# Two gated cross-attention layers, each followed by top-k routed expert networks

A Trainium2 kernel in raw Bass, and a series of changes to it. Each change is traced through the code, then its result is given.

The kernel runs attention and then experts for each of two layers over 64 batches, and a last phase adds the gathered expert outputs to `x_all` and stores them. In attention Pool, PE, ACT and DVE walk the same steps `(r, b)`, one batch per step, while the router work of each four-batch block is spread over later steps by `due`. PE does the transposes and matmuls into PSUM, ACT evacuates PSUM and normalises the rows again for sorting, DVE does statistics, softmax and routing, and Pool finishes the variances and issues the indirect DMAs to `xs` and from `ys`. Counting semaphores, shared between the layers, order these engines inside a phase. Between phases Pool, PE, ACT and DVE each drain and increment `phase_end`.

## The inputs

The reference program's inputs, by name, type and shape:

~~~text
x: float32 [64, 128, 128]
ctx_1024: float32 [64, 77, 128]
mask_Bx1xSxS2_if1: int32 [64, 1, 128, 77]
mask_BxS2_ff1: float32 [64, 77]
g_xattn: float32 [2]
g_ffn: float32 [2]
L0_xattn_Wv: float32 [128, 128]
L0_xattn_Wk: float32 [128, 128]
L0_xattn_Wq: float32 [128, 128]
L0_xattn_Wo: float32 [128, 128]
L0_xattn_bo: float32 [128]
L0_ffn_router_w: float32 [128, 8]
L0_ffn_up_w: float32 [8, 128, 512]
L0_ffn_down_w: float32 [8, 512, 128]
L1_xattn_Wq: float32 [128, 128]
L1_xattn_bq: float32 [128]
L1_xattn_Wk: float32 [128, 128]
L1_xattn_bk: float32 [128]
L1_xattn_Wv: float32 [128, 128]
L1_xattn_bv: float32 [128]
L1_xattn_Wo: float32 [128, 128]
L1_xattn_bo: float32 [128]
L1_ffn_rw1: float32 [128, 512]
L1_ffn_rb1: float32 [512]
L1_ffn_rw2: float32 [512, 8]
L1_ffn_rb2: float32 [8]
L1_ffn_W1: float32 [8, 128, 512]
L1_ffn_b1: float32 [8, 512]
L1_ffn_W2: float32 [8, 512, 128]
L1_ffn_b2: float32 [8, 128]
~~~

## The kernel

This version passes the check below. Parts that the changes do not touch are left out, as marked.

~~~python
from contextlib import ExitStack
import numpy as np
import concourse.bass as bass
from concourse import mybir
F32 = mybir.dt.float32
F16 = mybir.dt.float16
BF16 = mybir.dt.bfloat16
I32 = mybir.dt.int32
ALU = mybir.AluOpType
ACT = mybir.ActivationFunctionType
AX = mybir.AxisListType.X
B, S, D = 64, 128, 128
K2 = 77
H, HD = 16, 8
G = 4
E, HID = 8, 512
C = HID // 128
TB = 4
NBLK = B // TB
TOK = TB * S
TOPK = (4, 2)
CAP = B * S + TOK
TILES = tuple(-(-(k * B * S // TOK + E - 1) // 2) * 2 for k in TOPK)
MAXT = max(TILES)
FREE = 320
INV = 1.0 / np.sqrt(np.float32(HD))
PEN0 = float(-1e20 * INV)
FMIN = float(np.finfo(np.float32).min)
EPS = 1e-5
BQ, BK, BV, BO1, BO0, B2, RB2 = 0, 512, 1024, 1152, 1280, 1408, 1408 + E * D
NBIAS = RB2 + E
C_ID, C_NQ, C_NK, C_SEL, C_UP, C_LOW, C_HALF, C_EPS = 0, 128, 129, 130, 133, 197, 261, 265
C_TRI = C_EPS + TB
C_K = C_TRI + 128
C_J = C_K + TOPK[0] * E
C_TAU = C_J + B * S // TOK
C_ROW0 = C_TAU + MAXT
NCONST = C_ROW0 + E
def wait(eng, sem, value):
    if isinstance(value, int) and value <= 0:
        return
    eng.wait_ge(sem, value)
def loaded(i, p):
    return 8 * (i - p) + 16
def flamingo(nc, x, ctx_in, mask0, mask1, gates_in, consts, wq, wk, wv, wo, biases, small, weights, out, xs, ys):
    with ExitStack() as ctx:
        def sb(name, shape, dt):
            return ctx.enter_context(nc.sbuf_tensor(name, shape, dt))
        def sem(name):
            return ctx.enter_context(nc.semaphore(name))
        made = {}
        def shared_sem(name):
            if name not in made:
                made[name] = sem(name)
            return made[name]
# ... lines 56 to 95 left out
        NP, NPT = H * K2, H * 128
# ... lines 97 to 128 left out
        idx_f = sb("idx_f", [128, TB, TOPK[0]], F32)
        idx4 = sb("idx4", [128, TB, TOPK[0]], I32)
        row_all = sb("row_all", [128, B, TOPK[0]], F32)
        idx_all = sb("idx_all", [128, B, TOPK[0]], I32)
        y_off = wide[:, 11 * TOK + 2 * MAXT * E:11 * TOK + 2 * MAXT * E + B * TOPK[0]].rearrange("p (b k) -> p b k", b=B)
        stat_all = sb("stat_all", [128, B, 2], F32)
        xc4 = sb("xc4", [128, TB, D], F32)
        junk = sb("junk", [128, 1], F32)
        spare = sb("spare", [128, 10], F32)
        idx_g = sb("idx_g", [128, 8 // min(TOPK), TOPK[0]], I32)
        gk_all = sb("gk_all", [128, B, TOPK[0]], F32)
        t_cnt = sb("t_cnt", [128, E], F32)
        t_gt = sb("t_gt", [128, E, B * S // TOK], F32)
        t_n = sb("t_n", [128, E], F32)
        t_low = sb("t_low", [1, E, E], F32)
        t_first = sb("t_first", [1, E], F32)
        t_last = sb("t_last", [1, 1], F32)
        t_tau = sb("t_tau", [1, MAXT], F32)
        t_ge, t_mul = (wide[0:1, at:at + MAXT * E].rearrange("p (t e) -> p t e", e=E) for at in (11 * TOK, 11 * TOK + MAXT * E))
# ... lines 148 to 152 left out
        ps_s = ctx.enter_context(nc.psum_tensor("ps_s", [128, 4, 512], F32))
        ps_a = ctx.enter_context(nc.psum_tensor("ps_a", [128, 512], F32))
        ps_b = ctx.enter_context(nc.psum_tensor("ps_b", [128, 512], F32))
        ps_6 = ctx.enter_context(nc.psum_tensor("ps_6", [128, 512], F32))
        ps_7 = ctx.enter_context(nc.psum_tensor("ps_7", [128, 512], F32))
        ident = cst[:, C_ID:C_ID + 128]
        def carry_waits(k):
            nc.gpsimd.tensor_tensor(spare[:, k:k + 1], cst[:, C_EPS:C_EPS + 1], cst[:, C_EPS:C_EPS + 1], ALU.add)
        names = ("setup_ld", "w_ld", "pen_ld", "const_ok", "bias_ok", "split_ok", "pen_moved", "rsplit_ok",
# ... lines 162 to 175 left out
        NLD = 16 * 9
# ... lines 177 to 182 left out
        def setup_pool(pool):
            nc.gpsimd.memset(v_s[:, :, :, :], 0.0).then_inc(m["setup_chain"], 1)
            nc.gpsimd.memset(ones_all[:, :], 0.0).then_inc(m["setup_chain"], 1)
            nc.gpsimd.memset(pen1[:, :, :], 0.0).then_inc(m["const_ok"], 1)
            nc.gpsimd.memset(full_bf[:, :], 1.0).then_inc(m["const_ok"], 1)
            nc.gpsimd.memset(sel_bf[:, TB, :], 0.0).then_inc(m["const_ok"], 1)
            pool.wait_ge(m["setup_chain"], 2)
# ... lines 190 to 194 left out
        def setup_act(act):
            act.wait_ge(m["setup_ld"], NLD)
            nc.scalar.activation(tg[:, :], tg[:, :], ACT.Tanh).then_inc(m["const_ok"], 1)
# ... lines 198 to 203 left out
        def setup_dve(dve):
            count = [0]
            chain_sem = m["bias_ok"]
            def chain(ins):
                count[0] += 1
                ins.then_inc(chain_sem, 1)
                dve.wait_ge(chain_sem, count[0])
            dve.wait_ge(m["setup_ld"], NLD)
            nc.vector.tensor_scalar(wq_s[:, :, :, :], wq_s[:, :, :, :], float(INV), None, ALU.mult).then_inc(m["const_ok"], 1)
            v, part, kept = bias_f[:, 0], bias_f[:, 1], bias_f[:, 2]
            sel = cst[0:3, C_SEL:C_SEL + 3]
# ... lines 215 to 230 left out
        BIAS_STEPS = 8 + 2 + 5 + 1 + 6
        NCONST_OK = 9
# ... lines 233 to 237 left out
        def attention(layer):
            o = layer * B
            n = ("x_ld0", "x_ld1", "ctx_ld0", "ctx_ld1", "mask_ld0", "mask_ld1", "pen", "st1", "st2", "st3", "st4", "xn", "xct", "xct_ev", "q", "q_hi", "q_st",
                 "kv", "v_ev", "k_hi", "k_st", "s", "mx", "sd", "p", "pt0", "pt1", "pt2", "pt3", "pe0", "pe1", "pe2", "pe3",
                 "u", "u_ev", "ut", "rden", "an", "a_t", "at_ev", "o", "x_new")
            s = {k: shared_sem("a_" + k) for k in n}
            neg_q, neg_k = cst[:, C_NQ:C_NQ + 1], cst[:, C_NK:C_NK + 1]
            K = TOPK[layer]
            CHAIN = 13 if layer else 9
            SORT = 13 if layer else 11
            PLACE = 14 if layer else 11
            rn = ("st", "st2", "st3", "st4", "xn", "xt", "hi", "lo", "hid", "h_ev", "h_hi", "h_lo", "l", "lg", "lmax", "sub", "exp",
                  "cmp", "cmq", "cms", "rank", "sel", "prod", "sum", "rec", "gate", "pos", "pos_ev", "end", "is_k", "pick", "idx_f", "idx", "gk", "xsc", "stat", "centred", "sorted",
                  "idx_g", "combined", "g_ld0", "g_ld1", "w_ld", "w_hi", "w_lo")
            z = {k: shared_sem("r_" + k) for k in rn}
            OR = layer * NBLK
            def xct_of(i):
                return i + 1
            def on(i):
                return not isinstance(i, int) or o <= i < o + B
            def block_on(r):
                return not isinstance(r, int) or OR <= r < OR + NBLK
            def due(r, b, step):
                return b == step % TB and block_on(r - step // TB)
            def sorted_count(R):
                return 16 * TB * (K * (R - OR) + layer * TOPK[0] * NBLK)
            def token_rows(R, b):
                return x_all[:, bass.ds((R - OR) * TB + b, 1), :].rearrange("s b d -> s (b d)")
            def steps(eng, f):
                for r in (0, 1, 2):
                    for b in range(TB):
# ... lines 269 to 275 left out
            def load(sp, i, p):
                if layer == 0:
                    wait(sp, s["st1"], i - 1)
                    sp.dma_start(x_all[:, bass.ds(i - o, 1), :], x[bass.ds(i - o, 1), :, :].rearrange("b s d -> s b d")).then_inc(s[f"x_ld{p}"], 16)
                wait(sp, s["xct"], xct_of(i - 2))
                sp.dma_start(ctx_s[:, p, :], ctx_in[bass.ds(i - o, 1), :, :].rearrange("b s d -> s (b d)")).then_inc(s[f"ctx_ld{p}"], 16)
# ... lines 282 to 284 left out
            def sp_prog(sp):
                if layer == 0:
                    setup_sp(sp)
                else:
                    sp.wait_ge(m["phase_end"], 2 * 4)
                load(sp, o, 0)
                load(sp, o + 1, 1)
                if layer == 0:
                    pen_sp(sp)
                with sp.Fori(o + 2, o + B - 1, 2) as i:
                    load(sp, i, 0)
                    load(sp, i + 1, 1)
            def pool_batch(pool, i, p):
                if layer == 0:
                    wait(pool, s[f"mask_ld{p}"], loaded(i, p))
                    wait(pool, s["s"], i - 1)
                wait(pool, s["st2"], i + 1)
                nc.gpsimd.tensor_tensor(rstd[:, p, :], mv[:, p, 1:2], cst[:, C_EPS:C_EPS + 1], ALU.add).then_inc(s["st3"], 1)
                if layer == 0:
                    nc.gpsimd.tensor_scalar(pen0[:, p, :], mask_s[:, p, :], 0, PEN0, ALU.is_equal, ALU.mult).then_inc(s["pen"], 1)
                wait(pool, s["st3"], i + 1)
                nc.gpsimd.tensor_tensor(rstd[:, p, :], rstd[:, p, :], cst[:, C_HALF:C_HALF + 1], ALU.pow).then_inc(s["st4"], 1)
            def pool_step(pool, r, b):
                i = r * TB + b
                if b == 2 and block_on(r - 1):
                    R = r - 1
                    pool.wait_ge(z["st2"], R + 1)
                    nc.gpsimd.tensor_tensor(rs4[:, :, 0], mv4[:, :, 1], cst[:, C_EPS:C_EPS + TB], ALU.add).then_inc(z["st3"], 1)
                    pool.wait_ge(z["st3"], R + 1)
                    nc.gpsimd.tensor_tensor(rs4[:, :, 0], rs4[:, :, 0], cst[:, C_HALF:C_HALF + TB], ALU.pow).then_inc(z["st4"], 1)
                if on(i + 2):
                    pool_batch(pool, i + 2, b % 2)
                if layer and on(i + 4):
                    gather(pool, i + 4, b % 2)
                for b_ in range(TB):
                    step = PLACE + (0 if layer else b_)
                    if due(r, b, step):
                        R = r - step // TB
                        if b_ == 0:
                            pool.wait_ge(z["xsc"], R + 1)
                            pool.wait_ge(z["idx"], R + 1)
                            carry_waits(6 + R % 4 if isinstance(R, int) else 1)
                        for k in range(K):
                            nc.gpsimd.indirect_dma_start(xs, bass.IndirectOffsetOnAxis(ap=idx4[:, b_, k:k + 1], axis=0),
                                                         xsc[:, b_, :], None).then_inc(z["sorted"], 16)
            def gather(pool, j, p):
                wait(pool, z["combined"], TOPK[0] * (j - o - 1))
                carry_waits(2)
                nc.gpsimd.tensor_copy(idx_g[:, p:p + 1, :], idx_all[:, bass.ds(j - o, 1), :]).then_inc(z["idx_g"], 1)
                pool.wait_ge(z["idx_g"], j - o + 1)
                carry_waits(3)
                for k in range(TOPK[0]):
                    nc.gpsimd.indirect_dma_start(yg[:, p * TOPK[0] + k, :], None, ys,
                                                 bass.IndirectOffsetOnAxis(ap=idx_g[:, p, k:k + 1], axis=0)).then_inc(z[f"g_ld{p}"], 16)
            def pool_prog(pool):
                if layer == 0:
                    setup_pool(pool)
                else:
                    pool.wait_ge(m["phase_end"], 2 * 4)
                    pool.wait_ge(shared_sem("f_y_st"), 16 * TILES[0])
                    for j in range(4):
                        gather(pool, o + j, j % 2)
                pool_batch(pool, o, 0)
                pool_batch(pool, o + 1, 1)
                steps(pool, pool_step)
                phase_end(pool)
            def next_transposes(pe, i, p):
                pe.wait_ge(s["xn"], i + 1)
                pe.wait_ge(s[f"ctx_ld{p}"], loaded(i, p))
                nc.tensor.transpose(ps_7[:, 0:128], xn[:, p, :], ident)
# ... lines 355 to 360 left out
            def token_transposes(pe, R):
                pe.wait_ge(z["xn"], R + 1)
                for b in range(TB):
                    mm = nc.tensor.transpose(ps_a[:, b * 128:(b + 1) * 128], xn4[:, b, :], ident)
                mm.then_inc(z["xt"], 1)
# ... lines 366 to 396 left out
            def pe_step(pe, r, b):
# ... lines 398 to 470 left out
                for b_ in range(TB):
                    step = 9 + b_ if layer else 8
                    if due(r, b, step):
                        R = r - step // TB
# ... lines 475 to 477 left out
                if on(i):
# ... lines 479 to 481 left out
                    if due(r, b, CHAIN):
                        pe.wait_ge(z["lg"], r - CHAIN // TB + 1)
                    for j in range(4):
                        o_ = ps_s[:, j, 0:G * K2].rearrange("q (g k) -> q g k", g=G)
# ... lines 486 to 501 left out
            def pe_prog(pe):
# ... lines 503 to 506 left out
                else:
                    pe.wait_ge(m["pen_moved"], 48)
                    pe.wait_ge(m["phase_end"], 2 * 4)
                next_transposes(pe, o, 0).then_inc(s["xct"], 1)
                steps(pe, pe_step)
                phase_end(pe)
            def evacuate_transposes(act, i, p):
                act.wait_ge(s["xct"], xct_of(i))
                nc.scalar.activation(xc_t[:, p, :], ps_7[:, 0:128 + K2], ACT.Copy).then_inc(s["xct_ev"], 1)
            def router_relu(act, R, b):
                act.wait_ge(z["hid"], R * TB - o + b + 1)
                wait(act, z["h_lo"], R * TB - o + b)
                wait(act, z["l"], R * TB + b)
                for c in range(C):
                    ins = nc.scalar.activation(h32[:, c, 0:128], ps_b[:, c * 128:(c + 1) * 128], ACT.Relu, bias=rb1_f[:, c:c + 1])
                ins.then_inc(z["h_ev"], 1)
                act.wait_ge(z["h_ev"], R * TB - o + b + 1)
                nc.scalar.activation(hr_hl[:, 0], h32[:, :, 0:128], ACT.Copy).then_inc(z["h_hi"], 1)
            def load_weights(act, r):
                act.dma_start(stage[:, :], weights[layer, bass.ds(r - OR, 1), :, :].rearrange("e d n -> d (e n)")).then_inc(z["w_ld"], 16)
            def normalise_again(act, R):
                act.wait_ge(z["stat"], R + 1)
                wait(act, z["sorted"], sorted_count(R))
                for b_ in range(TB):
                    ins = nc.scalar.activation(xc4[:, b_, :], token_rows(R, b_), ACT.Identity,
                                               bias=stat_all[:, bass.ds((R - OR) * TB + b_, 1), 0:1].rearrange("p b k -> p (b k)"))
                ins.then_inc(z["centred"], 1)
                act.wait_ge(z["centred"], R + 1)
                for b_ in range(TB):
                    ins = nc.scalar.activation(xsc[:, b_, :], xc4[:, b_, :], ACT.Copy,
                                               scale=stat_all[:, bass.ds((R - OR) * TB + b_, 1), 1:2].rearrange("p b k -> p (b k)"))
                ins.then_inc(z["xsc"], 1)
            def act_step(act, r, b):
                i = r * TB + b
                if b == 0 and block_on(r):
                    act.wait_ge(z["w_ld"], 16 * (r + 1))
                    nc.scalar.activation(w_hl[:, 0, bass.ds(r - OR, 1), :].rearrange("d e n -> d (e n)"), stage[:, :], ACT.Copy).then_inc(z["w_hi"], 1)
                if b == 2 and block_on(r) and block_on(r + 1):
                    act.wait_ge(z["w_lo"], r + 1)
# ... lines 546 to 548 left out
                def evacuate(j):
                    act.wait_ge(s[f"pt{j}"], t + 1)
                    ps = (ps_a, ps_b)[j % 2]
                    nc.scalar.activation(pt_s[:, j, :, :].rearrange("k g q -> k (g q)"), ps[0:K2, :], ACT.Copy).then_inc(s[f"pe{j}"], 1)
                if due(r, b, 8):
                    act.wait_ge(z["xt"], r - 1)
                    nc.scalar.activation(xt_hl[:, 0, :], ps_a[:, :], ACT.Copy).then_inc(z["hi"], 1)
                if on(i):
                    act.wait_ge(s["q"], i + 1)
                    wait(act, s["q_st"], i)
                    nc.scalar.activation(q_hi[:, :, :].rearrange("p g q -> p (g q)"), ps_6[:, :], ACT.Copy).then_inc(s["q_hi"], 1)
                if on(t):
                    evacuate(0)
                    evacuate(1)
                if on(w):
                    act.wait_ge(s["a_t"], w + 1)
                    nc.scalar.activation(at[:, :], ps_7[:, 0:128], ACT.Copy).then_inc(s["at_ev"], 1)
                if on(t):
                    evacuate(2)
                    evacuate(3)
                if due(r, b, SORT):
                    normalise_again(act, r - SORT // TB)
                if on(i):
                    act.wait_ge(s["kv"], i + 1)
                    nc.scalar.activation(v_s[:, b, :, 0:HD], ps_6[0:K2, G * K2:G * K2 + 128].rearrange("k (h d) -> k h d", h=H),
                                         ACT.Copy).then_inc(s["v_ev"], 1)
                    wait(act, s["k_st"], i)
                    nc.scalar.activation(k_hi[:, :, :].rearrange("p g k -> p (g k)"), ps_6[:, 0:G * K2], ACT.Copy).then_inc(s["k_hi"], 1)
                if on(t):
                    act.wait_ge(s["u"], t + 1)
                    nc.scalar.activation(u_s[:, :, :].rearrange("p g q -> p (g q)"), ps_a[:, :], ACT.Copy).then_inc(s["u_ev"], 1)
                if on(i + 1):
                    evacuate_transposes(act, i + 1, 1 - p)
# ... lines 582 to 589 left out
                if due(r, b, CHAIN):
                    act.wait_ge(z["sub"], r - CHAIN // TB + 1)
                    nc.scalar.activation(lg[:, :, :], lg[:, :, :], ACT.Exp).then_inc(z["exp"], 1)
            def act_prog(act):
# ... lines 594 to 596 left out
                else:
                    act.wait_ge(m["phase_end"], 2 * 4)
                load_weights(act, OR)
                evacuate_transposes(act, o, 0)
                steps(act, act_step)
                phase_end(act)
            def norm_stats(dve, i, p):
# ... lines 604 to 606 left out
                elif isinstance(i, int):
                    dve.wait_ge(z["combined"], TOPK[0] * (i - o + 1))
                if isinstance(i, int):
                    wait(dve, s["xn"], i - 1)
                nc.vector.bn_stats(stats[:, p, :], xb).then_inc(s["st1"], 1)
            def norm_aggregate(p):
                nc.vector.bn_aggr(mv[:, p, :], stats[:, p, :]).then_inc(s["st2"], 1)
            def normalise(dve, i, p, n):
# ... lines 615 to 617 left out
                nc.vector.tensor_scalar(xn[:, p, :], x_all[:, bass.ds(i - o, 1), :].rearrange("s b d -> s (b d)"), mv[:, p, 0:1], rstd[:, p, :],
                                        ALU.subtract, ALU.mult).then_inc(s["xn"], 1)
            def router_logits_out(dve, R):
                dve.wait_ge(z["l"], R * TB + TB)
                nc.vector.tensor_copy(lg[:, :, :].rearrange("p b e -> p (b e)"), ps_s[:, 0, FREE + 128:FREE + 128 + TB * E]).then_inc(z["lg"], 1)
            def router_pick(dve, R):
                dve.wait_ge(z["lg"], R + 1)
                mine = lg[:, :, :].unsqueeze(3).broadcast_to([128, TB, E, E])
                other = lg[:, :, :].unsqueeze(2).broadcast_to([128, TB, E, E])
                nc.vector.tensor_tensor(cmp_a[:, :, :, :], other, mine, ALU.is_gt)
                nc.vector.tensor_tensor(cmp_b[:, :, :, :], other, mine, ALU.is_equal).then_inc(z["cmp"], 1)
                nc.vector.tensor_reduce(lmax[:, :], lg[:, :, :], AX, ALU.max).then_inc(z["lmax"], 1)
                dve.wait_ge(z["lmax"], R + 1)
                nc.vector.tensor_tensor(lg[:, :, :], lg[:, :, :], lmax[:, :].unsqueeze(2).broadcast_to([128, TB, E]), ALU.subtract).then_inc(z["sub"], 1)
                dve.wait_ge(z["cmp"], R + 1)
                low = cst[:, C_LOW:C_LOW + E * E].rearrange("p (a b) -> p a b", a=E).unsqueeze(1).broadcast_to([128, TB, E, E])
                nc.vector.tensor_tensor(cmp_b[:, :, :, :], cmp_b[:, :, :, :], low, ALU.mult).then_inc(z["cmq"], 1)
                dve.wait_ge(z["cmq"], R + 1)
                nc.vector.tensor_tensor(cmp_a[:, :, :, :], cmp_a[:, :, :, :], cmp_b[:, :, :, :], ALU.add).then_inc(z["cms"], 1)
                dve.wait_ge(z["cms"], R + 1)
                nc.vector.tensor_reduce(rank[:, :, :], cmp_a[:, :, :, :], AX, ALU.add).then_inc(z["rank"], 1)
                dve.wait_ge(z["rank"], R + 1)
                nc.vector.tensor_scalar(sel_bf[:, 0:TB, :], rank[:, :, :], float(K), None, ALU.is_lt).then_inc(z["sel"], 1)
            def router_gates(dve, R):
                dve.wait_ge(z["sel"], R + 1)
                dve.wait_ge(z["exp"], R + 1)
                nc.vector.tensor_tensor(lg[:, :, :], lg[:, :, :], sel_bf[:, 0:TB, :], ALU.mult).then_inc(z["prod"], 1)
                dve.wait_ge(z["prod"], R + 1)
                nc.vector.tensor_reduce(lsum[:, :], lg[:, :, :], AX, ALU.add).then_inc(z["sum"], 1)
                dve.wait_ge(z["sum"], R + 1)
                nc.vector.reciprocal(lsum[:, :], lsum[:, :]).then_inc(z["rec"], 1)
                dve.wait_ge(z["rec"], R + 1)
                nc.vector.scalar_tensor_tensor(gate[:, :, :], lg[:, :, :], tg[:, 2 + layer:3 + layer],
                                               lsum[:, :].unsqueeze(2).broadcast_to([128, TB, E]), ALU.mult, ALU.mult).then_inc(z["gate"], 1)
# ... lines 652 to 658 left out
            def token_rows_and_gates(dve, R):
                shape = [128, TB, K, E]
                of_k = is_k[:, :, 0:K, :]
                nc.vector.tensor_tensor(of_k, rank[:, :, :].unsqueeze(2).broadcast_to(shape),
                                        cst[:, C_K:C_K + K * E].rearrange("p (k e) -> p k e", k=K).unsqueeze(1).broadcast_to(shape),
                                        ALU.is_equal).then_inc(z["is_k"], 1)
                dve.wait_ge(z["is_k"], R + 1)
                dve.wait_ge(z["end"], R + 1)
                dve.wait_ge(z["gate"], R + 1)
                nc.vector.tensor_tensor(pick[:, :, 0:K, :], of_k, pos[:, :, :].unsqueeze(2).broadcast_to(shape), ALU.mult)
                nc.vector.tensor_tensor(pick2[:, :, 0:K, :], of_k, gate[:, :, :].unsqueeze(2).broadcast_to(shape), ALU.mult).then_inc(z["pick"], 1)
                dve.wait_ge(z["pick"], R + 1)
                nc.vector.tensor_reduce(idx_f[:, :, 0:K], pick[:, :, 0:K, :], AX, ALU.add).then_inc(z["idx_f"], 1)
                nc.vector.tensor_reduce(gk_all[:, bass.ds((R - OR) * TB, TB), 0:K], pick2[:, :, 0:K, :], AX, ALU.add).then_inc(z["gk"], 1)
                dve.wait_ge(z["idx_f"], R + 1)
                wait(dve, z["sorted"], sorted_count(R))
                nc.vector.tensor_copy(row_all[:, bass.ds((R - OR) * TB, TB), 0:K], idx_f[:, :, 0:K])
                nc.vector.tensor_copy(idx4[:, :, 0:K], idx_f[:, :, 0:K]).then_inc(z["idx"], 1)
            def combine(dve, j, p, ks=range(TOPK[0])):
                xb = x_all[:, bass.ds(j - o, 1), :].rearrange("s b d -> s (b d)")
                for k in ks:
                    if k == 0:
                        dve.wait_ge(z[f"g_ld{p}"], 8 * TOPK[0] * (j - o - p) + 16 * TOPK[0])
                    wait(dve, z["combined"], TOPK[0] * (j - o) + k)
                    nc.vector.scalar_tensor_tensor(xb, yg[:, p * TOPK[0] + k, :], gk_all[:, bass.ds(j - o, 1), k:k + 1].rearrange("s b k -> s (b k)"),
                                                   xb, ALU.mult, ALU.add).then_inc(z["combined"], 1)
            def router_split(dve, R, b):
                dve.wait_ge(z["h_hi"], R * TB - o + b + 1)
                nc.vector.tensor_tensor(hr_hl[:, 1], h32[:, :, 0:128], hr_hl[:, 0], ALU.subtract).then_inc(z["h_lo"], 1)
            def dve_step(dve, r, b):
# ... lines 689 to 699 left out
                if on(w):
# ... lines 701 to 704 left out
                    nc.vector.tensor_tensor(an[:, :, :], ut[:, :, 0:HD], rden[:, :].unsqueeze(2).broadcast_to([128, H, HD]),
                                            ALU.mult).then_inc(s["an"], 1)
                if due(r, b, 8):
                    dve.wait_ge(z["hi"], r - 1)
                    nc.vector.tensor_tensor(xt_hl[:, 1, :], ps_a[:, :], xt_hl[:, 0, :], ALU.subtract).then_inc(z["lo"], 1)
                if on(i):
                    wait(dve, s["xn"], i + 1)
                    if layer and on(i + 2):
                        dve.wait_ge(z["combined"], TOPK[0] * (i - o + 3))
                    dve.wait_ge(s["q_hi"], i + 1)
                    nc.vector.scalar_tensor_tensor(q_st[:, :, :].rearrange("p g q -> p (g q)"), q_hi[:, :, :].rearrange("p g q -> p (g q)"), neg_q,
                                                   ps_6[:, :], ALU.mult, ALU.add).then_inc(s["q_st"], 1)
                if on(k):
                    dve.wait_ge(s["mx"], k + 1)
# ... lines 719 to 721 left out
                if on(w):
                    dve.wait_ge(s["o"], w + 1)
                    xb = x_all[:, bass.ds(w - o, 1), :].rearrange("s b d -> s (b d)")
                    nc.vector.scalar_tensor_tensor(xb, ps_7[:, 0:128], tg[:, layer:layer + 1], xb, ALU.mult, ALU.add).then_inc(s["x_new"], 1)
                if on(i + 2):
                    norm_stats(dve, i + 2, p)
                if due(r, b, 6):
                    dve.wait_ge(s["x_new"], w + 1)
                if on(i + 1):
                    normalise(dve, i + 1, 1 - p, i + 3 if on(i + 2) else 0)
                if on(i + 2):
                    norm_aggregate(p)
                if due(r, b, 6):
                    for b_ in range(TB):
                        ins = nc.vector.bn_stats(st4[:, b_, :], token_rows(r - 1, b_))
                    ins.then_inc(z["st"], 1)
                if layer and on(i + 3):
                    combine(dve, i + 3, 1 - p, (0,))
                if layer:
                    for b_ in range(TB):
                        if due(r, b, 9 + b_):
                            router_split(dve, r - (9 + b_) // TB, b_)
                if layer and on(i + 3):
                    combine(dve, i + 3, 1 - p, (1,))
                if on(i):
                    dve.wait_ge(s["k_hi"], i + 1)
                    nc.vector.scalar_tensor_tensor(k_st[:, :, :].rearrange("p g k -> p (g k)"), k_hi[:, :, :].rearrange("p g k -> p (g k)"), neg_k,
                                                   ps_6[:, 0:G * K2], ALU.mult, ALU.add).then_inc(s["k_st"], 1)
                if due(r, b, 6):
                    dve.wait_ge(z["st"], r)
                    nc.vector.memset(junk[:, :], 0.0)
                    for b_ in range(TB):
                        ins = nc.vector.bn_aggr(mv4[:, b_, :], st4[:, b_, :])
                    ins.then_inc(z["st2"], 1)
                if due(r, b, 7):
                    dve.wait_ge(z["st4"], r)
                    wait(dve, z["xt"], r - 1)
                    for b_ in range(TB):
                        ins = nc.vector.tensor_scalar(xn4[:, b_, :], token_rows(r - 1, b_), mv4[:, b_, 0:1], rs4[:, b_, :], ALU.subtract, ALU.mult)
                    ins.then_inc(z["xn"], 1)
                    of_block = stat_all[:, bass.ds((r - 1 - OR) * TB, TB), :]
                    nc.vector.tensor_scalar(of_block[:, :, 0:1], mv4[:, :, 0:1], -1.0, None, ALU.mult)
                    nc.vector.tensor_copy(of_block[:, :, 1:2], rs4[:, :, :]).then_inc(z["stat"], 1)
                if b == 1 and block_on(r):
                    dve.wait_ge(z["w_hi"], r + 1)
                    wt = w_hl[:, :, bass.ds(r - OR, 1), :].rearrange("d t e n -> d t (e n)")
                    nc.vector.tensor_tensor(wt[:, 1], stage[:, :], wt[:, 0], ALU.subtract).then_inc(z["w_lo"], 1)
                if layer and on(i + 3):
                    combine(dve, i + 3, 1 - p, (2, 3))
                if due(r, b, CHAIN):
                    router_pick(dve, r - CHAIN // TB)
                    router_gates(dve, r - CHAIN // TB)
                if due(r, b, PLACE):
                    token_rows_and_gates(dve, r - PLACE // TB)
            def dve_prog(dve):
                if layer == 0:
                    setup_dve(dve)
                    dve.wait_ge(m["const_ok"], NCONST_OK)
                else:
                    dve.wait_ge(m["phase_end"], 2 * 4)
                nc.vector.tensor_copy(row_end[:, :], cst[:, C_ROW0:C_ROW0 + E])
                if layer:
                    for j in range(3):
                        combine(dve, o + j, j % 2)
                norm_stats(dve, o, 0)
                norm_stats(dve, o + 1, 1)
                dve.wait_ge(s["st1"], o + 2)
                norm_aggregate(0)
                norm_aggregate(1)
                normalise(dve, o, 0, 0)
                steps(dve, dve_step)
                phase_end(dve)
# ... lines 794 to 797 left out
            progs["dve"].append(dve_prog)
        def phase_end(eng):
            eng.drain().then_inc(m["phase_end"], 1)
        st4 = sb("st4", [128, TB, 6], F32)
        mv4 = sb("mv4", [128, TB, 2], F32)
        rs4 = sb("rs4", [128, TB, 1], F32)
        def experts(layer):
            o = layer * TILES[0]
            NT = TILES[layer]
# ... lines 807 to 812 left out
            base = (1 + 2 * layer) * 4
            def row_of(eng, u):
                return eng.value_load(tab_row[0:1, bass.ds(u - o, 1)], min_val=0, max_val=E * CAP - TOK)
            def experts_of(eng, u, count):
                return nc.values_load_multi_w_load_instructions(tab_e[0:1, bass.ds(u - o, count)], engines=(eng.engine,), min_val=0, max_val=E - 1)[1]
            def expert_of(eng, u):
                return eng.value_load(tab_e[0:1, bass.ds(u - o, 1)], min_val=0, max_val=E - 1)
            def sp_prog(sp):
                if layer:
                    sp.wait_ge(m["phase_end"], 2 * 4)
                sp.wait_ge(s["tab_ok"], layer + 1)
                for e in range(E):
# ... lines 825 to 937 left out
            def pool_prog(pool):
                pool.wait_ge(m["phase_end"], base)
                phase_end(pool)
            def tile_table(dve):
                STEPS = 16
                count = [STEPS * layer]
                def chain(ins):
                    count[0] += 1
                    ins.then_inc(s["tab"], 1)
                    dve.wait_ge(s["tab"], count[0])
                row0 = cst[:, C_ROW0:C_ROW0 + E]
                NJ = B * S // TOK
                chain(nc.vector.tensor_tensor(t_cnt[:, :], row_end[:, :], row0, ALU.subtract))
                chain(nc.vector.tensor_tensor(t_gt[:, :, :], t_cnt[:, :].unsqueeze(2).broadcast_to([128, E, NJ]),
                                              cst[:, C_J:C_J + NJ].unsqueeze(1).broadcast_to([128, E, NJ]), ALU.is_gt))
                chain(nc.vector.tensor_reduce(t_n[:, :], t_gt[:, :, :], AX, ALU.add))
                chain(nc.vector.tensor_tensor(t_low[:, :, :], t_n[0:1, :].unsqueeze(1).broadcast_to([1, E, E]),
                                              cst[0:1, C_LOW:C_LOW + E * E].rearrange("p (a b) -> p a b", a=E), ALU.mult))
                nc.vector.tensor_reduce(t_last[:, :], t_n[0:1, :], AX, ALU.add)
                chain(nc.vector.tensor_reduce(t_first[:, :], t_low[:, :, :], AX, ALU.add))
                chain(nc.vector.tensor_scalar(t_last[:, :], t_last[:, :], -1.0, None, ALU.add))
                nc.vector.tensor_scalar(t_step[:, 1:E], t_n[:, 0:E - 1], -float(TOK), float(CAP), ALU.mult, ALU.add)
                chain(nc.vector.tensor_scalar(t_tau[:, :], cst[0:1, C_TAU:C_TAU + MAXT], t_last[:, 0:1], None, ALU.min))
                shape = [1, MAXT, E - 1]
                ge = t_ge[:, :, 1:E]
                chain(nc.vector.tensor_tensor(ge, t_tau[:, :].unsqueeze(2).broadcast_to(shape),
                                              t_first[:, 1:E].unsqueeze(1).broadcast_to(shape), ALU.is_ge))
                nc.vector.tensor_reduce(t_row[:, :], ge, AX, ALU.add)
                chain(nc.vector.tensor_tensor(t_mul[:, :, 1:E], ge, t_step[0:1, 1:E].unsqueeze(1).broadcast_to(shape), ALU.mult))
                nc.vector.tensor_copy(end_i[:, :], row_end[0:1, :])
                chain(nc.vector.tensor_copy(tab_e[:, :], t_row[:, :]))
                chain(nc.vector.tensor_reduce(t_row[:, :], t_mul[:, :, 1:E], AX, ALU.add))
                chain(nc.vector.scalar_tensor_tensor(t_row[:, :], t_tau[:, :], float(TOK), t_row[:, :], ALU.mult, ALU.add))
                nc.vector.tensor_copy(tab_row[:, :], t_row[:, :]).then_inc(s["tab_ok"], 1)
                K = TOPK[layer]
                many = [128, B, K, E - 1]
                rows = row_all[:, :, 0:K]
                work = h32[:, :, :].rearrange("p c n -> p (c n)")[:, 0:B * K * (E - 1)].rearrange("p (b k e) -> p b k e", b=B, k=K)
                for k in range(K):
                    ins = nc.vector.tensor_tensor(work[:, :, k], rows[:, :, k:k + 1].broadcast_to([128, B, E - 1]),
                                                  row0[:, 1:E].unsqueeze(1).broadcast_to([128, B, E - 1]), ALU.is_ge)
                chain(ins)
                for k in range(K):
                    ins = nc.vector.tensor_tensor(work[:, :, k], work[:, :, k], t_step[:, 1:E].unsqueeze(1).broadcast_to([128, B, E - 1]), ALU.mult)
                chain(ins)
                chain(nc.vector.tensor_reduce(y_off[:, :, 0:K], work, AX, ALU.add))
                chain(nc.vector.tensor_tensor(idx_all[:, :, 0:K], rows, y_off[:, :, 0:K], ALU.subtract))
                assert count[0] == STEPS * (layer + 1)
            def dve_prog(dve):
                if layer == 0:
                    nc.vector.memset(zeros, 0.0)
                dve.wait_ge(m["phase_end"], base)
                tile_table(dve)
                def tokens_lo(u, p):
                    dve.wait_ge(s["x_hi"], u + 1)
                    nc.vector.tensor_tensor(xt2[:, p, 1, :], ps_6[:, :], xt2[:, p, 0, :], ALU.subtract).then_inc(s["x_lo"], 1)
                def hidden(u, p):
                    for c in range(C):
                        dve.wait_ge(evs[c], u + 1)
                        if c == 0:
                            wait(dve, s["y"], u - 1)
                        nc.vector.tensor_copy(h_hl[:, p, 0, c, :], h32[:, c, :]).then_inc(his[c], 1)
                        dve.wait_ge(his[c], u + 1)
                        nc.vector.tensor_tensor(h_hl[:, p, 1, c, :], h32[:, c, :], h_hl[:, p, 0, c, :], ALU.subtract).then_inc(los[c], 1)
                def pair(u):
                    hidden(u + 1, 1)
                    tokens_lo(u + 2, 0)
                    hidden(u + 2, 0)
                    tokens_lo(u + 3, 1)
                tokens_lo(o, 0)
                hidden(o, 0)
                tokens_lo(o + 1, 1)
                pair(o)
                with dve.Fori(o + 2, o + NT - 3, 2) as u:
                    pair(u)
                hidden(o + NT - 1, 1)
                phase_end(dve)
            progs["sp"].append(sp_prog)
            progs["pool"].append(pool_prog)
            progs["pe"].append(pe_prog)
            progs["act"].append(act_prog)
            progs["dve"].append(dve_prog)
        def finish():
            K, NB = TOPK[1], 8 // TOPK[1]
            ld = [shared_sem(f"e_ld{p}") for p in range(NB)]
            copied, summed = shared_sem("e_idx"), shared_sem("e_sum")
            def pool_prog(pool):
                pool.wait_ge(m["phase_end"], 4 * 4)
                pool.wait_ge(shared_sem("f_y_st"), 16 * sum(TILES))
                def gather(j, p):
                    wait(pool, summed, K * (j - NB + 1))
                    carry_waits(4)
                    nc.gpsimd.tensor_copy(idx_g[:, p:p + 1, :], idx_all[:, bass.ds(j, 1), :]).then_inc(copied, 1)
                    pool.wait_ge(copied, j + 1)
                    carry_waits(5)
                    for k in range(K):
                        nc.gpsimd.indirect_dma_start(yg[:, p * K + k, :], None, ys,
                                                     bass.IndirectOffsetOnAxis(ap=idx_g[:, p, k:k + 1], axis=0)).then_inc(ld[p], 16)
                for j in range(NB):
                    gather(j, j)
                with pool.Fori(NB, B - NB + 1, NB) as j:
                    for p in range(NB):
                        gather(j + p, p)
            def dve_prog(dve):
                dve.wait_ge(m["phase_end"], 4 * 4)
                def combine(j, p):
                    dve.wait_ge(ld[p], (j - p) * (16 * K // NB) + 16 * K)
                    xb = x_all[:, bass.ds(j, 1), :].rearrange("s b d -> s (b d)")
                    for k in range(K):
                        wait(dve, summed, K * j + k)
                        nc.vector.scalar_tensor_tensor(xb, yg[:, p * K + k, :], gk_all[:, bass.ds(j, 1), k:k + 1].rearrange("s b k -> s (b k)"),
                                                       xb, ALU.mult, ALU.add).then_inc(summed, 1)
                for j in range(NB):
                    combine(j, j)
                with dve.Fori(NB, B - NB + 1, NB) as j:
                    for p in range(NB):
                        combine(j + p, p)
            progs["pool"].append(pool_prog)
            progs["dve"].append(dve_prog)
            return summed, K
        for layer in range(2):
            attention(layer)
            experts(layer)
        summed, per_batch = finish()
        def store(sp):
            for k in range(8):
                sp.wait_ge(summed, 8 * (k + 1) * per_batch)
                sp.dma_start(out[k * 8:(k + 1) * 8].rearrange("b s d -> s b d"), x_all[:, k * 8:(k + 1) * 8, :]).then_inc(m["out_st"], 16)
            sp.wait_ge(m["out_st"], 128)
        @block.sync
        def _(sp):
            for f in progs["sp"]:
                f(sp)
            store(sp)
        @block.gpsimd
        def _(pool):
            for f in progs["pool"]:
                f(pool)
        @block.scalar
        def _(act):
            for f in progs["act"]:
                f(act)
        @block.vector
        def _(dve):
            for f in progs["dve"]:
                f(dve)
        @block.tensor
        def _(pe):
            for f in progs["pe"]:
                f(pe)
def kernel(**inputs):
# ... lines 1089 to 1098 left out
    def stacks(name):
        both = [stack(a[f"L{l}_xattn_{name}"], G).T.reshape(D, G, 128) for l in range(2)]
        return np.ascontiguousarray(np.stack(both, 1))
    def both_t(name):
        return np.ascontiguousarray(np.stack([a[f"L{l}_xattn_{name}"].T for l in range(2)], 1))
# ... lines 1104 to 1135 left out
    t = {k: nc.dram_tensor(f"in_{k}", v.shape, mybir.dt.from_np(v.dtype), kind="ExternalInput").ap() for k, v in arrays.items()}
    out = nc.dram_tensor("out_0", (B, S, D), mybir.dt.float32, kind="ExternalOutput").ap()
    xs, ys = (nc.dram_tensor(n, (rows, D), mybir.dt.float32, kind="Internal").ap()
# ... lines 1139 to 1144 left out
~~~

## The check

Each version is built for the chip and then run in the instruction-level simulator with its race detector on. The run must end, and the outputs must be finite and agree with the reference within bounds. A version can fail by a data race (a PSUM bank conflict among them), a semaphore race, a deadlock, NaN or inf, wrong values, a read of memory that it has not written, or a refusal by the build. The simulator fills memory that was never written with NaN and refuses most reads of bytes that still belong to an earlier tile.

## Change 1, to the kernel above

~~~diff
--- before.py
+++ after.py
@@ -244,8 +244,8 @@
             neg_q, neg_k = cst[:, C_NQ:C_NQ + 1], cst[:, C_NK:C_NK + 1]
             K = TOPK[layer]
             CHAIN = 13 if layer else 9
-            SORT = 13 if layer else 11
-            PLACE = 14 if layer else 11
+            SORT = 14 if layer else 11
+            PLACE = 15 if layer else 11
             rn = ("st", "st2", "st3", "st4", "xn", "xt", "hi", "lo", "hid", "h_ev", "h_hi", "h_lo", "l", "lg", "lmax", "sub", "exp",
                   "cmp", "cmq", "cms", "rank", "sel", "prod", "sum", "rec", "gate", "pos", "pos_ev", "end", "is_k", "pick", "idx_f", "idx", "gk", "xsc", "stat", "centred", "sorted",
                   "idx_g", "combined", "g_ld0", "g_ld1", "w_ld", "w_hi", "w_lo")
@@ -306,18 +306,18 @@
                 nc.gpsimd.tensor_tensor(rstd[:, p, :], rstd[:, p, :], cst[:, C_HALF:C_HALF + 1], ALU.pow).then_inc(s["st4"], 1)
             def pool_step(pool, r, b):
                 i = r * TB + b
+                if on(i + 2):
+                    pool_batch(pool, i + 2, b % 2)
+                if layer and on(i + 4):
+                    gather(pool, i + 4, b % 2)
                 if b == 2 and block_on(r - 1):
                     R = r - 1
                     pool.wait_ge(z["st2"], R + 1)
                     nc.gpsimd.tensor_tensor(rs4[:, :, 0], mv4[:, :, 1], cst[:, C_EPS:C_EPS + TB], ALU.add).then_inc(z["st3"], 1)
                     pool.wait_ge(z["st3"], R + 1)
                     nc.gpsimd.tensor_tensor(rs4[:, :, 0], rs4[:, :, 0], cst[:, C_HALF:C_HALF + TB], ALU.pow).then_inc(z["st4"], 1)
-                if on(i + 2):
-                    pool_batch(pool, i + 2, b % 2)
-                if layer and on(i + 4):
-                    gather(pool, i + 4, b % 2)
                 for b_ in range(TB):
-                    step = PLACE + (0 if layer else b_)
+                    step = PLACE + (0 if layer else b_ // 2)
                     if due(r, b, step):
                         R = r - step // TB
                         if b_ == 0:
@@ -525,13 +525,13 @@
             def load_weights(act, r):
                 act.dma_start(stage[:, :], weights[layer, bass.ds(r - OR, 1), :, :].rearrange("e d n -> d (e n)")).then_inc(z["w_ld"], 16)
             def normalise_again(act, R):
-                act.wait_ge(z["stat"], R + 1)
+                act.wait_ge(z["stat"], R - OR + 1)
                 wait(act, z["sorted"], sorted_count(R))
                 for b_ in range(TB):
                     ins = nc.scalar.activation(xc4[:, b_, :], token_rows(R, b_), ACT.Identity,
                                                bias=stat_all[:, bass.ds((R - OR) * TB + b_, 1), 0:1].rearrange("p b k -> p (b k)"))
                 ins.then_inc(z["centred"], 1)
-                act.wait_ge(z["centred"], R + 1)
+                act.wait_ge(z["centred"], R - OR + 1)
                 for b_ in range(TB):
                     ins = nc.scalar.activation(xsc[:, b_, :], xc4[:, b_, :], ACT.Copy,
                                                scale=stat_all[:, bass.ds((R - OR) * TB + b_, 1), 1:2].rearrange("p b k -> p (b k)"))
@@ -566,8 +566,13 @@
                 if on(t):
                     evacuate(2)
                     evacuate(3)
-                if due(r, b, SORT):
+                if layer and due(r, b, SORT):
                     normalise_again(act, r - SORT // TB)
+                if not layer and due(r, b, SORT):
+                    R = r - SORT // TB
+                    act.wait_ge(z["xn"], R + 1)
+                    wait(act, z["sorted"], sorted_count(R))
+                    nc.scalar.activation(xsc[:, :, :], xn4[:, :, :], ACT.Copy).then_inc(z["xsc"], 1)
                 if on(i):
                     act.wait_ge(s["kv"], i + 1)
                     nc.scalar.activation(v_s[:, b, :, 0:HD], ps_6[0:K2, G * K2:G * K2 + 128].rearrange("k (h d) -> k h d", h=H),
@@ -755,10 +760,13 @@
                     ins.then_inc(z["st2"], 1)
                 if due(r, b, 7):
                     dve.wait_ge(z["st4"], r)
+                    if layer == 0:
+                        wait(dve, z["xsc"], r - 1)
                     wait(dve, z["xt"], r - 1)
                     for b_ in range(TB):
                         ins = nc.vector.tensor_scalar(xn4[:, b_, :], token_rows(r - 1, b_), mv4[:, b_, 0:1], rs4[:, b_, :], ALU.subtract, ALU.mult)
                     ins.then_inc(z["xn"], 1)
+                if layer and due(r, b, 7):
                     of_block = stat_all[:, bass.ds((r - 1 - OR) * TB, TB), :]
                     nc.vector.tensor_scalar(of_block[:, :, 0:1], mv4[:, :, 0:1], -1.0, None, ALU.mult)
                     nc.vector.tensor_copy(of_block[:, :, 1:2], rs4[:, :, :]).then_inc(z["stat"], 1)
@@ -770,7 +778,8 @@
                     combine(dve, i + 3, 1 - p, (2, 3))
                 if due(r, b, CHAIN):
                     router_pick(dve, r - CHAIN // TB)
-                    router_gates(dve, r - CHAIN // TB)
+                if due(r, b, CHAIN + 1):
+                    router_gates(dve, r - (CHAIN + 1) // TB)
                 if due(r, b, PLACE):
                     token_rows_and_gates(dve, r - PLACE // TB)
             def dve_prog(dve):
~~~

The change makes layer 0 copy `xn4` into `xsc` instead of calling `normalise_again`, moves layer 1's `SORT` and `PLACE` one step later, runs `router_gates` a step after `router_pick`, and reorders `pool_step`. Two things are to be checked: whether `xn4` keeps each block's rows until ACT has copied them in layer 0, and whether layer 1's waits on `stat` and `centred` match those semaphores' increments.

DVE writes `xn4` for block `r - 1` at step 7, which has `b` equal to 3, and increments `xn`. In layer 0 ACT copies block `r - 2` at `SORT` 11, in the same `r` and `b`, after `act.wait_ge(z["xn"], R + 1)`. Before its write DVE executes `wait(dve, z["xsc"], r - 1)`, and the copy of block `r - 2` gives increment `r - 1` of `xsc`. The copy itself needs `sorted` at 256 per earlier block. Block `r - 3` issues its last scatters at step 12, which is `b` 0 of this `r`. All of this lies before DVE's wait, so the rows are kept and no circle arises.

`normalise_again` and the writes to `stat_all` now run only in layer 1, so `stat` and `centred` each get 16 increments, all there. Block `R` makes increment `R - OR + 1`, the value that both waits name. `xsc` still rises once per block in both layers, so Pool's `R + 1` stays right. Pool's new order follows DVE's `norm_aggregate(p)`, then `bn_aggr` into `mv4`.

Verdict: it passes the check.

Result: the version passed the check.

## Change 2, to the kernel above

~~~diff
--- before.py
+++ after.py
@@ -244,7 +244,7 @@
             neg_q, neg_k = cst[:, C_NQ:C_NQ + 1], cst[:, C_NK:C_NK + 1]
             K = TOPK[layer]
             CHAIN = 13 if layer else 9
-            SORT = 13 if layer else 11
+            SORT = 13 if layer else 10
             PLACE = 14 if layer else 11
             rn = ("st", "st2", "st3", "st4", "xn", "xt", "hi", "lo", "hid", "h_ev", "h_hi", "h_lo", "l", "lg", "lmax", "sub", "exp",
                   "cmp", "cmq", "cms", "rank", "sel", "prod", "sum", "rec", "gate", "pos", "pos_ev", "end", "is_k", "pick", "idx_f", "idx", "gk", "xsc", "stat", "centred", "sorted",
~~~

The change makes ACT run `normalise_again` in layer 0 at step 10 instead of step 11, with `PLACE` left as it was. Two things are to be checked: whether the `sorted` count that ACT awaits can be reached without any work that ACT does later in that step, and whether `stat_all` holds a block's statistics before `normalise_again` reads them.

In layer 0 `sorted_count(R)` is 256 per earlier block: four batches, four scatters each, 16 per scatter. Pool issues a block's batches at steps 11 to 14. With `SORT` 10, ACT asks for them at `r = R + 2`, `b` 2, and step 14 of block `R - 1` falls in that very step. Block 0 awaits 0 and passes. Block 1, at `r` 3, awaits 256 where three batches have given 192; the last 64 are Pool's work in this step.

Pool's step with `b` 2 begins with `pool.wait_ge(z["st2"], R + 1)`, here 3. DVE gives that increment on `bn_aggr` into `mv4`, after `dve.wait_ge(s["k_hi"], i + 1)`, here 15. ACT issues the fifteenth `k_hi` copy after `normalise_again` in its program. So ACT waits for Pool, Pool for DVE, and DVE for ACT.

`stat_all` is written at step 7, ACT waits for `stat` at `R + 1`, and each block has its own rows, so that place holds. The circle over `sorted`, `st2` and `k_hi` stops the kernel.

Verdict: it deadlocks.

Result: the version deadlocked.

~~~text
DeadlockException: Deadlock detected!
simulate(): machine quiescent with 13 timeline(s) still parked — deadlock:
  Core 0: ACT waits for PL, PL waits for DVE, DVE waits for ACT.
  The program has branches, so an instruction said to be still to come may never run.
  Core 0: ACT is stuck at I-13877 (FusedRegOps, just before kernel.py:531): r_sorted (Sem190) is 192 and must be >= 256. PL I-856 (DMACopy, kernel.py:328) adds 16 on each pass of its loop, and PL is stuck in that loop at I-888; 115 more instructions would add to it.
  Core 0: PL is stuck at I-888 (TensorTensor, kernel.py:312): r_st2 (Sem154) is 2 and must be >= 3. DVE I-4622 (BNStatsAggregat
~~~

## Change 3, on top of change 1

This one passes the check and is taken as given; later changes start from it.

~~~diff
--- before.py
+++ after.py
@@ -135,7 +135,7 @@
         xc4 = sb("xc4", [128, TB, D], F32)
         junk = sb("junk", [128, 1], F32)
         spare = sb("spare", [128, 10], F32)
-        idx_g = sb("idx_g", [128, 8 // min(TOPK), TOPK[0]], I32)
+        idx_g = sb("idx_g", [128, 4 * TB, TOPK[0]], I32)
         gk_all = sb("gk_all", [128, B, TOPK[0]], F32)
         t_cnt = sb("t_cnt", [128, E], F32)
         t_gt = sb("t_gt", [128, E, B * S // TOK], F32)
@@ -995,7 +995,6 @@
             def dve_prog(dve):
                 if layer == 0:
                     nc.vector.memset(zeros, 0.0)
-                dve.wait_ge(m["phase_end"], base)
                 tile_table(dve)
                 def tokens_lo(u, p):
                     dve.wait_ge(s["x_hi"], u + 1)
@@ -1027,40 +1026,42 @@
             progs["act"].append(act_prog)
             progs["dve"].append(dve_prog)
         def finish():
-            K, NB = TOPK[1], 8 // TOPK[1]
-            ld = [shared_sem(f"e_ld{p}") for p in range(NB)]
+            K, NG = TOPK[1], 4
+            yf = wide[:, TOK:TOK + NG * TB * K * D].rearrange("p (a d) -> p a d", d=D)
+            ld = [shared_sem(f"e_ld{q}") for q in range(NG)]
             copied, summed = shared_sem("e_idx"), shared_sem("e_sum")
+            def groups(eng, f):
+                for g in range(NG):
+                    f(eng, g, g)
+                with eng.Fori(NG, B // TB - NG + 1, NG) as g:
+                    for q in range(NG):
+                        f(eng, g + q, q)
+            def gather(pool, g, q):
+                wait(pool, summed, K * TB * (g - NG + 1))
+                carry_waits(4)
+                nc.gpsimd.tensor_copy(idx_g[:, q * TB:(q + 1) * TB, 0:K], idx_all[:, bass.ds(g * TB, TB), 0:K]).then_inc(copied, 1)
+                pool.wait_ge(copied, g + 1)
+                carry_waits(5)
+                for b in range(TB):
+                    for k in range(K):
+                        nc.gpsimd.indirect_dma_start(yf[:, (q * TB + b) * K + k, :], None, ys,
+                                                     bass.IndirectOffsetOnAxis(ap=idx_g[:, q * TB + b, k:k + 1], axis=0)).then_inc(ld[q], 16)
+            def combine(dve, g, q):
+                dve.wait_ge(ld[q], (g - q) * (16 * TB * K // NG) + 16 * TB * K)
+                for k in range(K):
+                    wait(dve, summed, K * TB * g + TB * k)
+                    for b in range(TB):
+                        xb = x_all[:, bass.ds(g * TB + b, 1), :].rearrange("s b d -> s (b d)")
+                        nc.vector.scalar_tensor_tensor(xb, yf[:, (q * TB + b) * K + k, :],
+                                                       gk_all[:, bass.ds(g * TB + b, 1), k:k + 1].rearrange("s b k -> s (b k)"),
+                                                       xb, ALU.mult, ALU.add).then_inc(summed, 1)
             def pool_prog(pool):
                 pool.wait_ge(m["phase_end"], 4 * 4)
                 pool.wait_ge(shared_sem("f_y_st"), 16 * sum(TILES))
-                def gather(j, p):
-                    wait(pool, summed, K * (j - NB + 1))
-                    carry_waits(4)
-                    nc.gpsimd.tensor_copy(idx_g[:, p:p + 1, :], idx_all[:, bass.ds(j, 1), :]).then_inc(copied, 1)
-                    pool.wait_ge(copied, j + 1)
-                    carry_waits(5)
-                    for k in range(K):
-                        nc.gpsimd.indirect_dma_start(yg[:, p * K + k, :], None, ys,
-                                                     bass.IndirectOffsetOnAxis(ap=idx_g[:, p, k:k + 1], axis=0)).then_inc(ld[p], 16)
-                for j in range(NB):
-                    gather(j, j)
-                with pool.Fori(NB, B - NB + 1, NB) as j:
-                    for p in range(NB):
-                        gather(j + p, p)
+                groups(pool, gather)
             def dve_prog(dve):
                 dve.wait_ge(m["phase_end"], 4 * 4)
-                def combine(j, p):
-                    dve.wait_ge(ld[p], (j - p) * (16 * K // NB) + 16 * K)
-                    xb = x_all[:, bass.ds(j, 1), :].rearrange("s b d -> s (b d)")
-                    for k in range(K):
-                        wait(dve, summed, K * j + k)
-                        nc.vector.scalar_tensor_tensor(xb, yg[:, p * K + k, :], gk_all[:, bass.ds(j, 1), k:k + 1].rearrange("s b k -> s (b k)"),
-                                                       xb, ALU.mult, ALU.add).then_inc(summed, 1)
-                for j in range(NB):
-                    combine(j, j)
-                with dve.Fori(NB, B - NB + 1, NB) as j:
-                    for p in range(NB):
-                        combine(j + p, p)
+                groups(dve, combine)
             progs["pool"].append(pool_prog)
             progs["dve"].append(dve_prog)
             return summed, K
~~~

## Change 4, on top of change 3

~~~diff
--- before.py
+++ after.py
@@ -740,14 +740,10 @@
                     for b_ in range(TB):
                         ins = nc.vector.bn_stats(st4[:, b_, :], token_rows(r - 1, b_))
                     ins.then_inc(z["st"], 1)
-                if layer and on(i + 3):
-                    combine(dve, i + 3, 1 - p, (0,))
                 if layer:
                     for b_ in range(TB):
                         if due(r, b, 9 + b_):
                             router_split(dve, r - (9 + b_) // TB, b_)
-                if layer and on(i + 3):
-                    combine(dve, i + 3, 1 - p, (1,))
                 if on(i):
                     dve.wait_ge(s["k_hi"], i + 1)
                     nc.vector.scalar_tensor_tensor(k_st[:, :, :].rearrange("p g k -> p (g k)"), k_hi[:, :, :].rearrange("p g k -> p (g k)"), neg_k,
@@ -978,6 +974,7 @@
                 chain(nc.vector.tensor_reduce(t_row[:, :], t_mul[:, :, 1:E], AX, ALU.add))
                 chain(nc.vector.scalar_tensor_tensor(t_row[:, :], t_tau[:, :], float(TOK), t_row[:, :], ALU.mult, ALU.add))
                 nc.vector.tensor_copy(tab_row[:, :], t_row[:, :]).then_inc(s["tab_ok"], 1)
+                dve.wait_ge(m["phase_end"], base)
                 K = TOPK[layer]
                 many = [128, B, K, E - 1]
                 rows = row_all[:, :, 0:K]
~~~

The change takes the `combine` calls for `(0,)` and `(1,)` out of `dve_step`, and makes `tile_table` wait on `phase_end` after it writes `tab_row`. Two things are to be checked: whether `phase_end` can reach `base` while DVE waits inside `tile_table`, and whether every `combined` count awaited in layer 1 is reached by the `combine` calls that the code makes.

On the queues of Pool, PE, ACT and DVE the attention program, which ends in `phase_end(eng)`, stands before the experts program. DVE has therefore given its own drain before it enters `tile_table`, and `tab_ok` is incremented ahead of the new wait. `base` is 4 or 12, four drains for each phase that has ended, and Pool, PE and ACT give theirs at the end of attention. That place holds.

In layer 1 `dve_prog` first calls `combine` for three batches with all four `ks`, which brings `combined` to 12. At `i = o` the remaining call is `combine(dve, i + 3, 1 - p, (2, 3))`. For `k` 2 it awaits `TOPK[0] * (j - o) + k`, which is 14. The increments 13 and 14 belonged to the removed `(0,)` and `(1,)`, so DVE waits for a count that its own later instructions alone would raise.

DVE never starts the next step. Pool there waits for `st2` at 68, which DVE's `norm_aggregate(p)` of that step would have given. Leaving out `k` 0 also drops the `g_ld` wait before `yg` is read, but the `combined` wait comes before that read. The kernel deadlocks.

Verdict: it deadlocks.

Result: the version deadlocked.

~~~text
DeadlockException: Deadlock detected!
simulate(): machine quiescent with 48 timeline(s) still parked — deadlock:
  core 0 I-10154: parked on DeviceAcquire { device: Engine { engine: PE, component: WAIT_STAGE }, role: OTHER, parts: DeviceParts { mask: 65535, mode: 0 } }
  core 0 I-10154: parked on SemWait { wait: SyncWait { sync_type: semaphore, id: 127, ant_name: Some("a_q_st"), wait_mode: sem_ge_imm, wait_value: Some(66), wait_reg: None }, receive_overhead_ns: 29 }
  core 0 I-10155: parked on DeviceAcquire { device: Engine { engine: PE, component: WAIT_STAGE }, role: OTHER, parts: DeviceParts { mask: 65535, mode: 0 } }
  core 0 I-10156: parked on DeviceAcquire { device: Engine { engine: PE, component: WAIT_STAGE }, role: OTHER, parts: DeviceParts { mask: 65535, mode: 0 } }
[cut]
~~~
